# A change to a kernel

A Trainium2 kernel in Tile. Each change is traced through the code before it is run; then its result is given, and at the end why.

## The inputs

From the reference program:

~~~python
kernel_name = 'mk_decoder_preln_d2_seqx_r4_004f61'
~~~

The reference program's inputs, by name, type and shape:

~~~text
x: float32 [32, 100, 256]
ctx_768: float32 [32, 361, 192]
mask_BxS2_bk0: bool [32, 361]
mask_1x1xSxS2_bk0: bool [1, 1, 100, 361]
L0_attn_w_qkv: float32 [256, 768]
L0_attn_w_proj: float32 [256, 256]
L0_xattn_ln_x_g: float32 [192]
L0_xattn_ln_x_b: float32 [192]
L0_xattn_ln_l_g: float32 [256]
L0_xattn_ln_l_b: float32 [256]
L0_xattn_qn_g: float32 [64]
L0_xattn_kn_g: float32 [64]
L0_xattn_Wq: float32 [256, 256]
L0_xattn_Wkv: float32 [512, 192]
L0_xattn_Wlkv: float32 [512, 256]
L0_xattn_Wo: float32 [256, 256]
L0_xattn_bo: float32 [256]
L0_ffn_in_proj_w: float32 [768, 256]
L0_ffn_in_proj_b: float32 [768]
L0_ffn_out_proj_w: float32 [256, 256]
L0_ffn_out_proj_b: float32 [256]
L0_ffn_gate_w: float32 [8, 256]
L0_ffn_gate_b: float32 [8]
L0_ffn_expert_w: float32 [8, 256, 256]
L0_ffn_expert_b: float32 [8, 256]
L0_ffn_ln1_w: float32 [256]
L0_ffn_ln1_b: float32 [256]
L0_ffn_ln2_w: float32 [256]
L0_ffn_ln2_b: float32 [256]
L1_attn_wq: float32 [256, 256]
L1_attn_bq: float32 [256]
L1_attn_wk: float32 [256, 256]
L1_attn_bk: float32 [256]
L1_attn_wv: float32 [256, 256]
L1_attn_bv: float32 [256]
L1_attn_wo: float32 [256, 256]
L1_attn_bo: float32 [256]
L1_attn_w1: float32 [16, 256]
L1_attn_b1: float32 [256]
L1_attn_w2: float32 [256, 16]
L1_attn_b2: float32 [16]
L1_attn_hadamard: float32 [8, 8]
L1_attn_rot: float32 [16, 8, 3]
L1_xattn_ln_gamma: float32 [256]
L1_xattn_ln_beta: float32 [256]
L1_xattn_Wq: float32 [256, 1024]
L1_xattn_Wkv: float32 [192, 2048]
L1_xattn_Wo: float32 [1024, 256]
L1_xattn_bo: float32 [256]
L1_ffn_shared_w1: float32 [1024, 256]
L1_ffn_shared_w2: float32 [256, 1024]
L1_ffn_experts_w1: float32 [8, 1024, 256]
L1_ffn_experts_w2: float32 [8, 256, 1024]
L1_ffn_gate_w: float32 [8, 256]
~~~

## The kernel

This version passes the check below. Parts that the changes do not touch are left out, as marked.

~~~python
from contextlib import ExitStack
import numpy as np
import concourse.bass as bass
import concourse.tile as tile
from concourse import mybir
from concourse.masks import make_identity
from concourse._compat import with_exitstack
F32 = mybir.dt.float32
U8 = mybir.dt.uint8
U32 = mybir.dt.uint32
I32 = mybir.dt.int32
AF = mybir.ActivationFunctionType
ALU = mybir.AluOpType
AX = mybir.AxisListType
P = 128
B, T, D = 32, 100, 256
S2, DC = 361, 192
G = 4
NG = B // G
GT = G * T
H = 16
XH = 4
E = 8
HID = 1024
NTOK = B * T
NCH = NTOK // 128
TILES = (2 * NTOK + E * 127) // 128
ROW = D + E + 1
# ... lines 29 to 43 left out
    at, out = 0, {}
# ... lines 45 to 51 left out
def kernel_body(ctx: ExitStack, tc: tile.TileContext, io: dict, out: bass.AP):
# ... lines 53 to 87 left out
    def bc(ap, axis, n):
        ap = ap.unsqueeze(axis)
        shape = list(ap.shape)
        shape[axis] = n
        return ap.to_broadcast(shape)
# ... lines 93 to 99 left out
    def evac_affine(dst, src, scale=None, bias=None):
# ... lines 101 to 106 left out
        elif scale is None:
            nc.vector.tensor_scalar(dst, src, bias, None, ALU.add)
        elif bias is None:
# ... lines 110 to 177 left out
    xrows = [xpool.tile([T, G, ROW], F32, tag=f"x{g}", name=f"x{g}") for g in range(NG)]
# ... lines 179 to 182 left out
    def open_weights(n, bufs=1):
# ... lines 184 to 204 left out
    for g in range(1, NG):
        load_x(g)
    def heads_attention(pool, w, wo, bias, norm, turn, res, fill):
        qTs, kTs, vas, sms, exs, eTs, backs, oTs, turned_ = {}, {}, {}, {}, {}, {}, {}, {}, {}
        def queries_or_keys(g, m):
# ... lines 210 to 218 left out
            if m < 2:
                for e, keep in enumerate((col("even"), col("odd"))):
# ... lines 221 to 225 left out
                    elif e == 0:
# ... lines 227 to 229 left out
            elif bias is None:
# ... lines 231 to 263 left out
            tok = slice(i * T, (i + 1) * T)
            both = [sc_tile() for _ in range(2)]
            for j in range(4):
                for r in range(4):
                    p0, c, e = 32 * r, j // 2, j % 2
                    nc.tensor.matmul(
                        both[r // 2][:T, r % 2, j * T : (j + 1) * T],
                        qTs[g][p0 : p0 + 32, e, c, tok], kTs[g][p0 : p0 + 32, c, tok],
                        start=True, stop=True,
                    )
            return both
        def masked(s, hf, ps):
            sm = pool.tile([T, 8, T], F32, tag="s", name="s", bufs=3)
            nc.vector.tensor_tensor(
                sm.rearrange("p (r j) k -> p r j k", r=2),
                ps[:T, :, :GT].rearrange("p r (j k) -> p r j k", k=T),
                bc(bc(causal, 1, 4), 1, 2), ALU.add,
            )
            sms[s, hf] = sm
        def lowered(s, hf):
            sm = sms[s, hf]
            nmx = small.tile([T, 8], F32, tag="nmx", name="nmx")
            nc.vector.tensor_reduce(nmx, sm, AX.X, ALU.max, negate=True)
            nc.gpsimd.tensor_tensor(sm, sm, bc(nmx, 2, T), ALU.add)
        def exponentials(s, hf):
            ex = pool.tile([T, 8, T], F32, tag="ex", name="ex", bufs=4)
            nc.scalar.activation(ex, sms.pop((s, hf)), AF.Exp, scale=0.25)
            exs[s, hf] = ex
        def turn_weights(s):
            for r in range(4):
                pt = mm_tile()
                for j in range(4):
                    nc.tensor.transpose(
                        pt[:T, j * T : (j + 1) * T], exs[s, r // 2][:, 4 * (r % 2) + j, :],
                        ident[:T, :T],
                    )
                eT = pool.tile([T, 4, T], F32, tag="eT", name="eT", bufs=5)
                nc.scalar.copy(eT.rearrange("p j q -> p (j q)"), pt[:T, :GT])
                eTs[s, r] = eT
            exs.pop((s, 0)), exs.pop((s, 1))
        def sums(s):
            po = mm_tile()
            for r in range(4):
                for j in range(4):
                    h0 = (8 * (j // 2) + 2 * r + j % 2) * 17
                    nc.tensor.matmul(
                        po[32 * j : 32 * j + 32, r * T : (r + 1) * T], vas[s][:, h0 : h0 + 32],
                        eTs[s, r][:, j, :], start=True, stop=True, tile_position=(0, 32 * j),
                    )
            back = pool.tile([P, GT], F32, tag="back", name="back")
            nc.scalar.copy(back, po[:, :GT])
            backs[s] = back
            vas.pop(s)
        def divided(s):
            pt = mm_tile()
            for r in range(4):
                nc.tensor.transpose(
                    pt[:T, r * P : (r + 1) * P], backs[s][:, r * T : (r + 1) * T], ident
                )
            p3 = pt[:T, :].rearrange("p (h d) -> p h d", d=32)
            rc = small.tile([T, H], F32, tag="rc", name="rc")
            nc.vector.reciprocal(rc, p3[:, :, 16])
            o = pool.tile([T, H, 16], F32, tag="o", name="o")
            nc.vector.tensor_tensor(o, p3[:, :, 0:16], bc(rc, 2, 16), ALU.mult)
            backs[s] = o
        def turn_sums(s):
            pt = mm_tile()
            for c in range(2):
                nc.tensor.transpose(
                    pt[:, c * T : (c + 1) * T],
                    backs[s][:, 8 * c : 8 * c + 8, :].rearrange("p h d -> p (h d)"),
                    ident[:T, :T],
                )
            oT = pool.tile([P, 2, T], F32, tag="oT", name="oT")
            nc.scalar.copy(oT.rearrange("p c t -> p (c t)"), pt[:, : 2 * T])
            oTs[s] = oT
            backs.pop(s)
        def output(s):
            oT = oTs.pop(s)
            ps = mm_tile()
# ... lines 344 to 350 stand in the diff
                queries_or_keys(0, m)
            values(0)
            ps = scores(0)
            for hf in range(2):
# ... lines 355 to 361 stand in the diff
                more = s + 1 < B
                if more:
                    ps = scores(s + 1)
                    masked(s + 1, 0, ps[0])
                if g < NG:
                    if i == 0:
                        turned_[g] = turn(g)
                    for m in ((0,), (1,), (2, 3), ())[i]:
                        queries_or_keys(g, m)
                if i >= 1 and g + 1 < NG:
                    norm(g + 1, i - 1)
                fill(s, 0)
                if 1 <= s <= B:
                    divided(s - 1)
# ... lines 376 to 381 stand in the diff
                if more:
                    lowered(s + 1, 1)
                    values(s + 1)
                if 1 <= s <= B:
                    turn_sums(s - 1)
                if more:
                    exponentials(s + 1, 0)
                if s < B:
                    sums(s)
                fill(s, 2)
                if 1 <= s <= B:
                    output(s - 1)
                if more:
                    exponentials(s + 1, 1)
                fill(s, 3)
    w1 = open_weights(1)
    x0_wa = w1.tile([P, 512], F32, name="x0_wa")
    nc.sync.dma_start(x0_wa, io["x0_wkv"][0:P])
    x0_wb = w1.tile([P, 512], F32, name="x0_wb")
    for e in range(2):
        nc.sync.dma_start(x0_wb[64 * e : 64 * e + 64], io["x0_wkv"][P:DC])
    x0_wl = weight(w1, "x0_wl", D, 768)
    x0_wo = weight(w1, "x0_wo", D, D)
    with tc.tile_pool(name="a0", bufs=2) as pool:
        xns = {}
        def norm(g, part):
            if part == 1:
                xns[g] = stats(xs[g], G, tag="n")
            elif part == 2:
                xn = pool.tile([T, G, D], F32, tag="xn", name="xn")
                centered(xn, xs[g], G, xns[g])
                xns[g] = xn
        def turn_group(g):
            xT = pool.tile([P, 2, GT], F32, tag="xT", name="xT", bufs=3)
            transposed(xT, xns.pop(g), tiles=mm_tile)
            return xT, xT
        def res(s, ps):
            xi = xs[s // G][:, s % G, :]
            nc.vector.tensor_tensor(xi, xi, ps, ALU.add)
        def fill(s, part):
            pass
        fill.steps = 0
        heads_attention(pool, a0_w, a0_wo, None, norm, turn_group, res, fill)
    close_weights(0)
    w2 = open_weights(2)
    f0_w = weight(w2, "f0_w", D, 768)
    f0_wo = weight(w2, "f0_wo", D, D)
    f0_wg = weight(w2, "f0_wg", D, P)
    f0_we = weight(w2, "f0_we", D, E * D)
    f0_eb = plain(w2, "f0_eb", [E, D])
    rope = plain(w2, "rope", [P, 3, T])
    kch = CCH + [(S2, T)]
    NK = S2 + T
    with tc.tile_pool(name="x0", bufs=2) as pool, tc.tile_pool(name="x0p", bufs=1) as fixed:
        cbuf, kbuf, mbuf = [], [], []
        for n in range(2):
            cb = fixed.tile([P, 3, DC], F32, tag=f"cb{n}", name=f"cb{n}")
            nc.gpsimd.memset(cb[96:128, 2, :], 0.0)
            cbuf.append(cb)
            mb = fixed.tile([T, NK], F32, tag=f"mb{n}", name=f"mb{n}")
            nc.gpsimd.memset(mb[:, S2:], 0.0)
            mbuf.append(mb)
        for n in range(3):
            kb = fixed.tile([P, 5, D], F32, tag=f"kb{n}", name=f"kb{n}")
            nc.gpsimd.memset(kb[96:128, 2:5, :], 0.0)
            kbuf.append(kb)
        gains = fixed.tile([P, 1], F32, name="gains")
        nc.vector.tensor_scalar(gains, col("x0_qg"), col("x0_kg"), -0.125, ALU.mult, ALU.mult)
        def latents(g, part):
            if part < 2:
                lns[g] = stats(xs[g], G, twice=True, tag="l", half=part, got=lns.get(g))
            else:
                ln = pool.tile([T, G, D], F32, tag="ln", name="ln", bufs=1)
                centered(ln, xs[g], G, lns[g])
                lns[g] = ln
        def latents_turned(ln):
            lnT = pool.tile([P, 2, GT], F32, tag="lnT", name="lnT")
            transposed(lnT, ln, "x0_lg", "x0_lb", tiles=mm_tile)
            return lnT
        cbs, cns, cTs, kbs, kns, vbs, kTs, exs, eTs, oTs = {}, {}, {}, {}, {}, {}, {}, {}, {}, {}
# ... lines 462 to 558 left out
        def keys_normed(b):
# ... lines 560 to 563 left out
            nc.gpsimd.tensor_tensor(
                kn_.rearrange("p k (h d) -> p (k h) d", d=64),
                kbs.pop(b).rearrange("p k (h d) -> p (k h) d", d=64), bc(rn, 2, 64), ALU.mult,
# ... lines 567 to 632 left out
        def divided(b, c):
# ... lines 634 to 637 left out
            nc.gpsimd.tensor_tensor(ex[:, two], ex[:, two], bc(rc, 2, NK), ALU.mult)
# ... lines 639 to 679 left out
        def at(b, f, *args):
            if 0 <= b < B:
                f(b, *args)
        with in_order():
# ... lines 684 to 688 left out
            latents(0, 1)
            latents(0, 2)
            context_normed(1, 0)
            lnTs[0] = latents_turned(lns.pop(0))
            for n in range(-4, B + 1):
                at(n + 6, context)
                at(n + 2, mask, 0)
                at(n + 2, squares)
                at(n + 1, keys_turned, 0)
                at(n, divided, 1)
                at(n + 1, keys_turned, 1)
                at(n - 1, output)
                at(n + 2, roots)
                at(n + 3, own_keys_values)
                for k in range(4):
                    at(n, turn_weights, k)
                at(n + 5, context_normed, 1)
                if 0 <= n + 4 < B:
                    context_turned(n + 4, 0)()
                g = (n + 4) // G + 1
                if (n + 4) % G == 3 and g < NG:
                    lnTs[g] = latents_turned(lns.pop(g))
                g = (n + 5) // G
                if (n + 5) % G >= 1 and g + 1 < NG:
                    latents(g + 1, (n + 5) % G - 1)
                at(n + 6, context_normed, 0)
                at(n + 2, keys_normed)
                at(n + 2, mask, 1)
                at(n + 3, keys_values, 0)
                at(n + 3, keys_values, 1)
                for c in range(2):
                    at(n + 1, scores, c)
                at(n, sums)
                out_ = context_turned(n + 4, 1) if 0 <= n + 4 < B else None
                at(n + 1, exponentials, 0)
                at(n, sums_out)
                at(n + 1, exponentials, 1)
                if out_:
                    out_()
                at(n + 1, divided, 0)
    def top2(pool, val, n, iota8, np_=T):
        top = small.tile([P, G, 8], F32, tag="top", name="top")
        idx = small.tile([P, G, 8], U32, tag="idx", name="idx")
        idf = small.tile([P, G, 2], F32, tag="idf", name="idf")
        hot = small.tile([P, 2, G, 8], F32, tag="hot", name="hot")
        for i in range(n):
            nc.vector.max(top[:np_, i, :], val[:, i, :])
            nc.vector.max_index(idx[:np_, i, :], top[:np_, i, :], val[:, i, :])
        nc.vector.tensor_copy(idf[:np_, :n, :], idx[:np_, :n, 0:2])
        for k in range(2):
            nc.vector.tensor_tensor(
                hot[:np_, k, :n, :], bc(iota8[:np_], 1, n),
                idf[:np_, :n, k : k + 1].to_broadcast([np_, n, 8]), ALU.is_equal,
            )
        return top, hot
    close_weights(1)
    w3 = open_weights(3)
    a1_w = weight(w3, "a1_w", D, 768)
    a1_wo = weight(w3, "a1_wo", D, D)
    a1_w1 = w3.tile([P, 2, D], F32, name="a1_w1")
    nc.gpsimd.memset(a1_w1, 0.0)
    for r in range(4):
        for e in range(2):
            p0 = 32 * r + 16 * e
            nc.sync.dma_start(a1_w1[p0 : p0 + 16, e, :], io["a1_w1"])
    a1_w2t = plain(w3, "a1_w2t", [16, D])
    a1_b2 = plain(w3, "a1_b2", [16, 1])
    a1_had = plain(w3, "a1_had", [16, 16])
    a1_hadT = plain(w3, "a1_hadT", [16, P])
    a1_rot = plain(w3, "a1_rot", [P, 16])
    a1_im = plain(w3, "a1_im", [P, P])
    a1_sum = plain(w3, "a1_sum", [P, 4, 32])
    a1_sel = plain(w3, "a1_sel", [P, 2, 32])
    with tc.tile_pool(name="f0", bufs=2) as pool:
        xls = {}
        xrTs, xlTs = {}, {}
        def norm(g, part):
            if part == 0:
                xls[g] = stats(xs[g], G, tag="n", shift=True)
            elif part == 1:
# ... lines 769 to 775 stand in the diff
                    ps = mm_tile()
                    for i in range(G):
                        nc.tensor.transpose(
# ... lines 779 to 796 stand in the diff
            xi = xls[s // G][:, s % G, :]
            nc.vector.tensor_tensor(xi, xi, ps, ALU.add)
        x1s, x1Ts, wts, accs = {}, {}, {}, {}
        parts = {}
        wt_dram = dram.tile([NG, E * GT], F32, name="wt_dram")
        def rows_of(g, part):
            xl = xls[g]
            if part == 0:
                nc.gpsimd.tensor_tensor(xl, xl, bc(row("f0_bo"), 1, G), ALU.add)
            elif part == 1:
                parts[g] = stats(xl, G, tag="r", shift=True)
            else:
                x1 = pool.tile([T, G, D], F32, tag="x1", name="x1")
                scaled(x1, xl, G, parts[g])
                x1s[g] = x1
                xls.pop(g)
        def gating(g, part):
            if part == 0:
                x1T = pool.tile([P, 2, GT], F32, tag="x1T", name="x1T")
                transposed(x1T, x1s.pop(g), "f0_ln1w", "f0_ln1b", tiles=mm_tile)
                pg = mm_tile()
                project(
                    pg[:, :GT], [f0_wg[:, c, :] for c in range(2)],
                    [x1T[:, c, :] for c in range(2)],
                )
                lgT = small.tile([E, GT], F32, tag="wtT", name="lgT", bufs=2)
                nc.scalar.activation(lgT, pg[:E, :GT], AF.Identity, bias=col("f0_gb", 0, E))
                x1Ts[g], parts[g] = x1T, lgT
                return
            if part == 1:
                lgT = parts[g]
                pg = mm_tile()
                for i in range(G):
                    nc.tensor.transpose(
                        pg[:T, i * E : (i + 1) * E], lgT[:, i * T : (i + 1) * T], ident[:E, :E]
                    )
                lg = small.tile([T, G, E], F32, tag="lg", name="lg")
                p3 = pg[:T, : G * E].rearrange("p (g e) -> p g e", e=E)
                nmx = small.tile([T, G], F32, tag="nmg", name="nmg")
                nc.vector.tensor_reduce(nmx, p3, AX.X, ALU.max, negate=True)
                nc.vector.tensor_tensor(lg, p3, bc(nmx, 2, E), ALU.add)
                nc.scalar.activation(lg, lg, AF.Exp)
                parts[g] = lg
                return
            lg = parts.pop(g)
            sm = small.tile([T, G], F32, tag="smg", name="smg")
            nc.vector.tensor_reduce(sm, lg, AX.X, ALU.add)
            nc.vector.reciprocal(sm, sm)
            gt = small.tile([T, G, E], F32, tag="gt", name="gt")
            nc.vector.tensor_tensor(gt, lg, bc(sm, 2, E), ALU.mult)
            _, hot = top2(pool, gt, G, row("iota", P))
            wt = small.tile([T, G, E], F32, tag="wt", name="wt")
            nc.vector.tensor_tensor(wt, hot[:T, 0], hot[:T, 1], ALU.add)
            nc.vector.tensor_tensor(wt, wt, gt, ALU.mult)
            wts[g] = [wt]
        def gates_turned(g):
            wt = wts[g][0]
            pw = mm_tile()
            for i in range(G):
                nc.tensor.matmul(
                    pw[:E, i * T : (i + 1) * T], wt[:, i, :], ident[:T, :T],
                    start=True, stop=True,
                )
            wtT = small.tile([E, GT], F32, tag="wtT", name="wtT", bufs=2)
            evac(wtT, pw[:E, :GT])
            nc.sync.dma_start(wt_dram[g].rearrange("(e t) -> e t", e=E), wtT)
            wts[g] = wtT
        wbs, xgs = {}, {}
        def gate(n):
            if n < E * NG:
                g, e = n // E, n % E
                wb = pool.tile([P, GT], F32, tag="wb", name="wb", bufs=3)
                nc.sync.dma_start(
                    wb, wt_dram[g : g + 1, e * GT : (e + 1) * GT].to_broadcast([P, GT])
                )
# ... lines 872 to 878 stand in the diff
            ps = mm_tile()
            at = slice(m * P, (m + 1) * P)
            if i == 0:
                nc.tensor.matmul(ps[:, :GT], f0_eb[:, at], wts[g], start=True, stop=False)
                if m == 0:
                    accs[g] = pool.tile([P, 2, GT], F32, tag="acc", name="acc", bufs=1)
            for e in range(2 * i, 2 * i + 2):
                for k in range(2):
                    nc.tensor.matmul(
                        ps[:, :GT], f0_we[:, k, e * D + m * P : e * D + (m + 1) * P],
                        xgs[E * g + e][:, k, :], start=(i > 0 and e == 2 * i and k == 0),
                        stop=(e == 2 * i + 1 and k == 1),
                    )
            acc = accs[g][:, m, :]
            nc.vector.tensor_tensor(
                acc, ps[:, :GT], x1Ts[g][:, m, :] if i == 0 else acc, ALU.add
            )
            if m == 1:
                xgs.pop(E * g + 2 * i), xgs.pop(E * g + 2 * i + 1)
        def end(g, part):
            if part == 0:
                yo = pool.tile([T, G, D], F32, tag="x1", name="yo")
                acc = accs.pop(g)
                x1Ts.pop(g)
                for i2 in range(2):
                    pt = mm_tile()
                    for i in range(2):
                        for c in range(2):
                            tok = slice((2 * i2 + i) * T, (2 * i2 + i + 1) * T)
                            nc.tensor.transpose(
                                pt[:T, i * D + c * P : i * D + (c + 1) * P], acc[:, c, tok], ident
                            )
                    nc.scalar.copy(
                        yo[:, 2 * i2 : 2 * i2 + 2, :].rearrange("p g d -> p (g d)"), pt[:T, :]
                    )
                x1s[g, "end"] = yo
            elif part == 1:
                parts[g, "end"] = stats(x1s[g, "end"], G, tag="e", shift=True)
            else:
                yo = x1s.pop((g, "end"))
                scaled(yo, yo, G, parts.pop((g, "end")))
                nc.gpsimd.tensor_tensor(yo, yo, bc(row("f0_ln2w"), 1, G), ALU.mult)
                nc.gpsimd.tensor_tensor(yo, yo, bc(row("f0_ln2b"), 1, G), ALU.add)
# ... lines 922 to 947 stand in the diff
        )
    close_weights(2)
    w4 = open_weights(4)
    x1_wq = weight(w4, "x1_wq", D, 1024)
    x1_wa = w4.tile([P, 2048], F32, name="x1_wa")
    nc.sync.dma_start(x1_wa, io["x1_wkv"][0:P])
    x1_wbk = w4.tile([P, 4, P], F32, name="x1_wbk")
    x1_wbv = w4.tile([P, 1024], F32, name="x1_wbv")
    for e in range(2):
        half = slice(64 * e, 64 * e + 64)
        nc.sync.dma_start(
            x1_wbk[half],
            io["x1_wkv"][P:DC, 0:1024].rearrange("p (m e n) -> e p m n", e=2, n=P)[e],
        )
        nc.sync.dma_start(x1_wbv[half], io["x1_wkv"][P:DC, 1024:2048])
    x1_wo = weight(w4, "x1_wo", 1024, D)
    share_psum(sc=3, mm=2)
    with tc.tile_pool(name="a1", bufs=2) as pool, tc.tile_pool(name="a1p", bufs=1) as fixed:
        cs = fixed.tile([P, 2, 16], F32, name="cs")
        for k, shift in enumerate((np.pi / 2, 0.0)):
            a = fixed.tile([P, 16], F32, tag=f"ang{k}", name=f"ang{k}")
            t = fixed.tile([P, 16], F32, tag=f"turns{k}", name=f"turns{k}")
            nc.vector.tensor_scalar(a, a1_rot, 0.5, float(shift), ALU.mult, ALU.add)
            nc.vector.tensor_scalar(
                t, a, float(1 / (2 * np.pi)), 12582912.0, ALU.mult, ALU.add
            )
            nc.vector.tensor_scalar(
                t, t, 12582912.0, float(-2 * np.pi), ALU.subtract, ALU.mult
            )
            nc.vector.tensor_tensor(a, a, t, ALU.add)
            nc.vector.tensor_scalar(a, a, 3.1415925, -3.1415925, ALU.min, ALU.max)
            nc.scalar.activation(cs[:, k], a, AF.Sin)
        w2h = fixed.tile([P, 2, 32], F32, name="w2h")
        nc.gpsimd.memset(w2h, 0.0)
        for c in range(2):
            ps = mm_tile()
            nc.tensor.matmul(
                ps[:, :16], a1_w2t[:, c * P : (c + 1) * P], a1_had, start=True, stop=True
            )
            evac(w2h[:, c, 0:16], ps[:, :16])
        ps = mm_tile()
        nc.tensor.matmul(ps[:, :1], a1_hadT, a1_b2, start=True, stop=True)
        b2h = fixed.tile([P, 1], F32, name="b2h")
        nc.vector.tensor_copy(b2h, ps[:, :1])
        xns, xTs, qks, vms, mos = {}, {}, {}, {}, {}
        def project_group(g, part):
            if part == 0:
                xns[g] = stats(xs[g], G, tag="n")
            elif part == 1:
                xn = pool.tile([T, G, D], F32, tag="xn", name="xn", bufs=1)
                centered(xn, xs[g], G, xns[g])
                xns[g] = xn
            elif part < 4:
                c = part - 2
                if c == 0:
                    xTs[g] = pool.tile([P, 2, GT], F32, tag="xT", name="xT")
                ps = mm_tile()
                for i in range(G):
                    nc.tensor.transpose(
                        ps[:, i * T : (i + 1) * T], xns[g][:, i, c * P : (c + 1) * P],
                        ident[:T, :T],
                    )
                nc.vector.tensor_copy(xTs[g][:, c, :], ps[:, :GT])
            elif part < 8:
                m = part - 4
                if m == 0:
                    qks[g] = pool.tile([P, 2, 2, GT], F32, tag="qk", name="qk")
                ps = mm_tile()
                project(
                    ps[:, :GT], [a1_w[:, k, m * P : (m + 1) * P] for k in range(2)],
                    [xTs[g][:, k, :] for k in range(2)],
                )
                nc.vector.tensor_scalar(
                    qks[g][:, m // 2, m % 2, :], ps[:, :GT],
                    col(("a1_bq", "a1_bk")[m // 2], m % 2), None, ALU.add,
                )
            elif part == 8:
                xm = pool.tile([P, 2, G], F32, tag="xm", name="xm")
                nc.vector.tensor_reduce(
                    xm, xTs[g].rearrange("p c (i t) -> p c i t", t=T), AX.X, ALU.add
                )
                vms[g] = xm
            elif part == 9:
# ... lines 1031 to 1045 left out
                nc.gpsimd.tensor_tensor(own, bc(vm, 3, 32), bc(a1_sel, 2, G), ALU.mult)
# ... lines 1047 to 1057 left out
        def first(g, m, i):
# ... lines 1059 to 1125 left out
        def attend(g, part):
# ... lines 1127 to 1157 left out
            if part == 2:
                nc.gpsimd.tensor_tensor(xs[g], xs[g], bc(row("a1_bo"), 1, G), ALU.add)
# ... lines 1160 to 1172 left out
        with in_order():
            for part in range(11):
                project_group(0, part)
            for n in range(16 * NG + 12):
                g, at = n // 16, n % 16
                if n >= 4 and n - 4 < 16 * NG:
                    second((n - 4) // 16, (n - 4) % 16 // 4, n % 4)
                if g < NG:
                    first(g, at // 4, n % 4)
                for back, f, *args in around[at]:
                    if 0 <= g + back < NG and not (f is rotated and (g + back, *args) not in ys):
# ... lines 1184 to 1200 left out
    pos = w5.tile([T, 2, B], U32, name="pos1")
    base = w5.tile([P, E], F32, name="base1")
    nc.vector.tensor_scalar(base, row("iota", P), float(RG), None, ALU.mult)
    before = w5.tile([T, 2, P], F32, name="before")
# ... lines 1205 to 1209 left out
    gated = {}
    def gating(pool, g, part):
        own = slice(g * G, (g + 1) * G)
        if part == 0:
            gated[g] = stats(xs[g], G, tag="n")
        elif part == 1:
            centered(xs[g], xs[g], G, gated[g])
# ... lines 1217 to 1219 left out
        elif part == 2:
            gT = pool.tile([P, 2, GT], F32, tag="lnT", name="gT", bufs=1)
            transposed(gT, xs[g], tiles=mm_tile)
            gated[g] = gT
        elif part == 3:
            pg = mm_tile()
            for i in range(G):
                project(
                    pg[:T, i * E : (i + 1) * E],
                    [gated[g][:, c, i * T : (i + 1) * T] for c in range(2)],
# ... lines 1230 to 1249 left out
            gated[g] = df, hots, hs, hc, hh
        elif part == 4:
            df, hots, hs, hc, hh = gated[g]
# ... lines 1253 to 1257 left out
            gates = xrows[g][:, :, D : D + E]
            nc.vector.tensor_tensor(gates, hots[:T, 0], bc(g0, 2, E), ALU.mult)
            nc.vector.tensor_tensor(hots[:T, 1], hots[:T, 1], bc(g1, 2, E), ALU.mult)
            nc.vector.tensor_tensor(gates, gates, hots[:T, 1], ALU.add)
        else:
            df, hots, hs, hc, hh = gated.pop(g)
# ... lines 1264 to 1276 left out
            at = w5.tile([T, G, E], F32, tag="at", name="at", bufs=2)
            nc.vector.tensor_tensor(
                at, pl[:T, :n].rearrange("p (i e) -> p i e", e=E), bc(base[:T], 1, G), ALU.add
# ... lines 1280 to 1292 left out
    with tc.tile_pool(name="x1", bufs=2) as pool, tc.tile_pool(name="x1p", bufs=1) as fixed:
# ... lines 1294 to 1306 left out
        some = fixed.tile([T, 2], F32, name="some")
# ... lines 1308 to 1410 left out
        def divided(u):
# ... lines 1412 to 1414 left out
            nc.gpsimd.tensor_tensor(ex, ex, bc(rc, 2, S2), ALU.mult)
# ... lines 1416 to 1489 left out
        NU = 4 * B
        qTs, kTs, vbs, exs, oTs, held, lns, lowered = {}, {}, {}, {}, {}, {}, {}, {}
        def part_of(n):
# ... lines 1493 to 1495 left out
            if g > 0 and 5 <= at < 9:
                gating(pool, g - 1, at - 3)
            if g + 1 < NG:
# ... lines 1499 to 1504 left out
        def norms_of(n):
            g, at = n // 16, n % 16
            if g > 0 and at in (3, 4):
                gating(pool, g - 1, at - 3)
            if g + 1 < NG and at in (5, 6):
                normed(g + 1, at - 5)
        def turn_of(n):
            if n >= 0:
                if n % 4 == 0 and n // 4 + 2 < B:
# ... lines 1514 to 1548 left out
        with in_order():
# ... lines 1550 to 1559 left out
            for part in range(3):
                finish(NG - 1, part)
# ... lines 1562 to 1598 left out
    def get(t):
        xg = blocks.tile([P, ROW], F32, tag="xg", name="xg", bufs=6)
        at = nc.sync.value_load(rows_at[0:1, t : t + 1], min_val=0, max_val=E * RG)
        load = nc.sync.dma_start(xg, sorted_dram[bass.ds(at, P), :])
# ... lines 1603 to 1610 left out
        xgs[t] = xg
    with tc.tile_pool(name="f1s", bufs=2, side="right") as pool, in_order(SP):
        xns_, xTs_, hTs, accs, held = {}, {}, {}, {}, {}
# ... lines 1614 to 1675 left out
        def blocks_of():
# ... lines 1677 to 1680 left out
            first = pool.tile([P, E], F32, tag="first", name="first", bufs=1)
            nc.vector.tensor_scalar(first, iota8, float(RG), None, ALU.mult)
            nc.vector.tensor_tensor(nb, base, first, ALU.subtract)
# ... lines 1684 to 1689 left out
            nc.vector.scalar_tensor_tensor(first, nb, -128.0, first, ALU.mult, ALU.add)
            le = pool.tile([P, TILES, E], F32, tag="le", name="le", bufs=1)
            nc.vector.tensor_tensor(le, bc(iota_f, 2, E), bc(end, 1, TILES), ALU.is_ge)
# ... lines 1693 to 1698 left out
            nc.vector.tensor_tensor(
                onehot, bc(iota8, 1, TILES), bc(ef, 2, E), ALU.is_equal
            )
            nc.vector.tensor_tensor(le, onehot, bc(first, 1, TILES), ALU.mult)
# ... lines 1703 to 1717 left out
        gating(pool, NG - 1, 0)
# ... lines 1719 to 1721 left out
        gating(pool, NG - 1, 1)
# ... lines 1723 to 1725 left out
        for n in range(len(units) + 2):
# ... lines 1727 to 1739 left out
            if n in (4, 8, 12, 14):
                gating(pool, NG - 1, {4: 2, 8: 3, 12: 4, 14: 5}[n])
            if n == 18:
                blocks_of()
            if n >= 16 and n % 2 == 0 and n < 32:
                nc.gpsimd.tensor_copy(pace, hTs[units[n]][0:1, 0:1])
                for k in range(2):
                    b = B - G + (n - 16) // 2
# ... lines 1748 to 1773 left out
    with tc.tile_pool(name="f1u", bufs=2, side="right") as pool, in_order(SP):
# ... lines 1775 to 1785 left out
        def first(t):
# ... lines 1787 to 1799 left out
        def second(t):
            e, hT, xg = experts_.pop(t), hgTs.pop(t), xgs.pop(t)
# ... lines 1802 to 1808 left out
            nc.vector.tensor_tensor(ge, xg[:, D : D + E], onehot[:, t, :], ALU.mult)
# ... lines 1810 to 1812 left out
            nc.gpsimd.indirect_dma_start(
                acc_dram[:, :],
                bass.IndirectOffsetOnAxis(
                    ap=xg[:, D + E : ROW].bitcast(U32), axis=0
# ... lines 1817 to 1819 left out
        for t in range(-2, TILES):
# ... lines 1821 to 1826 left out
            if 0 <= t + 1 < TILES:
                first(t + 1)
# ... lines 1829 to 1847 left out
def _layout(a):
# ... lines 1849 to 1854 left out
    rope = np.stack([cos[:, 0::2].T, sin[:, 0::2].T, sin[:, 1::2].T], axis=1).astype(f)
# ... lines 1856 to 1894 left out
    return {
# ... lines 1896 to 1900 left out
        "causal": causal, "rope": rope, "a1_sel": sel,
# ... lines 1902 to 1923 left out
def kernel(**inputs):
# ... lines 1925 to 1938 left out
    return r.results[0]["out_x"].reshape(B, T, D)
~~~

## The check

Each version is built for the chip and then run in the instruction-level simulator with its race detector on. The run must end, and the outputs must be finite and agree with the reference within bounds. A version can fail by a data race, a semaphore race, a deadlock, NaN or inf, wrong values, a read of memory that it has not written, or a refusal by the build. The simulator fills memory that was never written with NaN and refuses most reads of bytes that still belong to an earlier tile. Tile gives a tile its slot at its first write; tiles of one tag take their slots in the order in which the code first writes them, while other ready work may be reordered; a deadlock over slots is found when the kernel is built.

## Change 1, to the kernel above

~~~diff
--- before.py
+++ after.py
@@ -344,7 +344,7 @@
             project(ps[:T, :D], [oT[:, k, :] for k in range(2)], [wo[:, k, :] for k in range(2)])
             res(s, ps[:T, :D])
         with in_order():
-            for part in range(3):
+            for part in range(4):
                 norm(0, part)
             turned_[0] = turn(0)
             for m in range(4):
@@ -355,7 +355,7 @@
                 masked(0, hf, ps[hf])
                 lowered(0, hf)
                 exponentials(0, hf)
-            for part in range(3):
+            for part in range(4):
                 norm(1, part)
             for s in range(B + 1 + fill.steps):
                 g, i = s // G + 1, s % G
@@ -376,6 +376,8 @@
                 if more:
                     lowered(s + 1, 0)
                     masked(s + 1, 1, ps[1])
+                if i == 3 and g + 1 < NG:
+                    norm(g + 1, 3)
                 if s < B:
                     turn_weights(s)
                 fill(s, 1)
@@ -769,7 +771,7 @@
                 xl = pool.tile([T, G, D], F32, tag="xl", name="xl", bufs=3)
                 scaled(xl, xs[g], G, xls[g])
                 xls[g] = xl
-            else:
+            elif part == 2:
                 xl2 = xls[g].rearrange("p g (d two) -> p g d two", two=2)
                 xlT = xlTs[g] = pool.tile([P, 2, GT], F32, tag="xlT", name="xlT")
                 for c in range(2):
@@ -779,18 +781,19 @@
                             ps[:, i * T : (i + 1) * T], xl2[:, i, :, c], ident[:T, :T]
                         )
                     nc.scalar.copy(xlT[:, c, :], ps[:, :GT])
+            if part == 3:
+                xlT = xlTs[g]
                 xrT = xrTs[g] = pool.tile([P, 2, GT], F32, tag="xrT", name="xrT")
                 xwT = pool.tile([P, 2, GT], F32, tag="xwT", name="xwT", bufs=1)
                 l4, r4, w4 = (
                     x.rearrange("p c (i t) -> p c i t", t=T) for x in (xlT, xrT, xwT)
                 )
-                first = nc.vector if g < 2 else nc.gpsimd
-                first.tensor_tensor(r4, l4, bc(bc(rope[:, 0], 1, G), 1, 2), ALU.mult)
+                nc.vector.tensor_tensor(r4, l4, bc(bc(rope[:, 0], 1, G), 1, 2), ALU.mult)
                 for c in range(2):
-                    nc.gpsimd.tensor_tensor(
+                    nc.vector.tensor_tensor(
                         w4[:, c], l4[:, 1 - c], bc(rope[:, 1 + c], 1, G), ALU.mult
                     )
-                nc.gpsimd.tensor_tensor(xrT, xrT, xwT, ALU.add)
+                nc.vector.tensor_tensor(xrT, xrT, xwT, ALU.add)
         def turn_group(g):
             return xrTs.pop(g), xlTs.pop(g)
         def res(s, ps):
@@ -872,7 +875,8 @@
                 wbs[n] = wb
         def gated(n):
             if n < E * NG:
-                xg = pool.tile([P, 2, GT], F32, tag="xg", name="xg")
+                tag = "xg" if n < 2 * (B - 2 * G) else ("xg", "xlT", "xrT")[(n // 2 + 1) % 3]
+                xg = pool.tile([P, 2, GT], F32, tag=tag, name="xg")
                 nc.vector.tensor_tensor(xg, x1Ts[n // E], bc(wbs.pop(n), 1, 2), ALU.mult)
                 xgs[n] = xg
         def experts(g, i, m):
@@ -922,26 +926,36 @@
                 nc.gpsimd.tensor_tensor(xs[g], xs[g], yo, ALU.add)
         def fill(s, part):
             g, i = s // G, s % G
+            n = 2 * (s - 2 * G - 1)
+            if part % 3 == 0:
+                upto = n + part // 3 + 1
+                if s >= B:
+                    upto += 2
+                if s < B + G:
+                    upto = min(upto, E * (NG - 1) - 1)
+                while done[0] <= min(upto, loads[0] - 1):
+                    gated(done[0])
+                    done[0] += 1
+                    gates()
             if 1 <= g <= NG:
                 for at, f, *args in (
                     (3, rows_of, 0), (4, rows_of, 1), (6, rows_of, 2), (9, gating, 0),
-                    (10, gating, 1), (12, gating, 2), (14, gates_turned),
+                    (10, gating, 1), (11, gating, 2), (14, gates_turned),
                 ):
                     if 4 * i + part == at:
                         f(g - 1, *args)
                         if at == 14:
-                            for n in range(3 if g == 1 else 1):
-                                gate(E * (g - 1) + n)
+                            stored[0] = E * g
+                            gates()
             if 3 <= g and i == 1 and part in (0, 1, 3):
                 end(g - 3, part)
-            n = 2 * (s - 2 * G - 1)
             if part in (1, 2) and 0 <= n < E * NG:
                 experts(n // E, n % E // 2, part - 1)
-            n += part // 3 + 1
-            if part % 3 == 0 and 0 <= n < E * NG:
-                gated(n)
-                if n % E != 5:
-                    gate(n + 3)
+        done, loads, stored = [0], [0], [0]
+        def gates():
+            while loads[0] < min(done[0] + 3, stored[0]):
+                gate(loads[0])
+                loads[0] += 1
         fill.steps = 2 * G + 1
         heads_attention(
             pool, f0_w, f0_wo, ("f0_bq", "f0_bk", "f0_bv"), norm, turn_group, res, fill
~~~

### Trace

1. Hunks in order.
(a) Two prologue loops become `range(4)`, for `norm(0, part)` and `norm(1, part)`.
(b) The main loop gains `norm(g + 1, 3)` at `i == 3`, after `masked(s + 1, 1, ps[1])`.
(c) f0's `norm` splits: part 2 fills `xlT`, part 3 fills `xrT` and `xwT`, with GpSimd operations moved to the Vector engine.
(d) `gated` draws its tile from tag `xg`, `xlT` or `xrT`.
(e) `fill` moves the gated work to its start with counters `done`, `loads`, `stored`. `gating` part 2 moves from 12 to 11, and `gates()` issues the `wb` loads.

2. Part 3 in the a0 block. Its `norm` has only `part == 1` and `elif part == 2`, so parts 0 and 3 fall through and do nothing. The added calls are harmless there.

3. Part 3 in f0. Does `xlTs[g]` exist first? In the prologue part 2 runs just before part 3. In the loop, at `i == 3`, `norm(g + 1, i - 1)` is part 2 and comes earlier in the same trip. At s=3, g=1, group 2 gets both parts. At s=23, g=6, group 7 gets both. At s=27, g=7, `g + 1 < NG` stops both. `turn_group` pops `xrTs` at the next trip's `i == 0` (s=4 for group 2), after part 3. The order holds.

4. Operand legality of the moved operations. `r4`, `l4`, `w4` and `rope` are SBUF F32, all starting at partition 0, so the Trainium skill's VectorE hazard of two SBUF inputs in different quadrants does not arise. The first multiply already ran on Vector for g < 2, with the same access pattern. `w4[:, c]`, `l4[:, 1 - c]` and the broadcast rope are a smaller three-dimensional form of it. `xrT + xwT` in place has output equal to one input, element for element. Tile supplies the waits between these operations, including the wait on the ACT copies that write `xlT`.

5. Slots of `xlT` and `xrT` in the main stage, two each. Group 2's `xlT` is written at s=3 into group 0's slot. Group 0's values are last taken by `values(3)`, issued at s=2. `queries_or_keys` of group 0 runs in the prologue, so its `xrT` slot is also free. Group 7 is written at s=23 into group 5's slot, whose last values are `values(23)`, issued at s=22. `xwT` has one buffer and is consumed within part 3. No wait points forward.

6. Gated schedule, by hand, with n = 2(s − 9).
At s=7 part 2: `stored` is 8 and `gates()` loads 0, 1, 2.
At s=8 part 3: n=−2, upto=0, so `gated(0)` runs and load 3 is issued.
At s=9 part 0: upto=1, so `gated(1)` runs. `experts` at parts 1 and 2 then find `xgs[0]` and `xgs[1]`.
At s=9 part 3: upto=2; the slot of tile 0 was last read by `experts` at part 2. This is the intended two-slot rhythm.

7. Group boundary. At s=11 part 0, `gated(5)` makes done 6, loads min(9, 8) = 8. At part 2 `stored` becomes 16, and loads becomes 9. At part 3 `gated(6)` proceeds. At s=12 part 3, `gated(8)` needs loads above 8, which holds. `x1Ts[1]` was set by `gating` part 0 at s=10 and `wt_dram` group 1 was stored at s=11, before any load of it. Since `done <= loads - 1` and loads never pass `stored`, no key can be missing.

8. The tail, where upto grows by 2.
s=31: done ends at 47, loads at 50 (`stored` 56).
s=32 part 0: n=46, upto 49, so 47, 48, 49 run; part 3 runs 50.
s=33: 51, then 52. s=34: 53, then 54.
s=35: 55 at part 0; part 3 is capped at 55. `stored` becomes 64 at part 2, loads 59.
s=36: 56, 57, then 58. s=37: 59, then 60. s=38: 61, then 62. s=39: 63.
`experts` reads n and n+1 at s = 9 + n/2, always after those numbers are done: 54, 55 at s=36; 62, 63 at s=40. `gated(56)` needs `x1Ts[7]`, set at s=34.

9. Tags in the tail. From n=48 the index is (n//2 + 1) % 3.
48, 49 → `xlT`; 50, 51 → `xrT`; 52, 53 → `xg`; 54, 55 → `xlT`; 56, 57 → `xrT`; 58, 59 → `xg`; 60, 61 → `xlT`; 62, 63 → `xrT`. All shapes are `[P, 2, GT]` F32, so no slot grows.
Does a slot still hold a live tile whose last reader is issued later? Group 6's `xlT` ends with `values(27)` at s=26, and group 7's with `values(31)` at s=30; 48 and 49 come at s=32. Group 7's `xrT` ends with its queries and keys at s=26; 50 and 51 come at s=32 and 33. These last uses rest on the `values` and query calls in the printed loop; the bodies of `values` and of part of `queries_or_keys` are left out.
52 reuses 46, read at s=32 parts 1 and 2, and is written at part 3 of s=33. 54 reuses 48, read at s=33, written s=34. 56 reuses 50, read at s=34, written s=36. 58 reuses 52, read at s=35, written s=36. 60 reuses 54, read at s=36, written at s=37 part 3. 62 reuses 56, read at s=37, written s=38. Every second member follows likewise, so the slot cycle does not close.

10. `wb`, three buffers. Load n requires n < done + 3, so `gated(n - 3)` is already issued when load n is. At s=32, before `gated(47)`, loads is 50, so 48 and 49 are already in. Load 50 waits only for 47. At the end loads is bounded by `stored` = 64, matching the guard in `gate`. No load is skipped or repeated, and `wbs.pop(n)` is called once for each n.

11. `gating` part 2 at 11, which is i=2 part 3. Part 1 ran at 10 and left `lg` in `parts[g]`; nothing between replaces that key. `gates_turned` reads `wts[g][0]` at 14. `experts` of an older group uses its own key. The shared tag `wtT` still goes lgT, wtT alternately; wtT of group 7 is written at s=35, and that of group 5 was last read by `experts` at s=29.

12. `acc` has one buffer. `end(g - 3, 0)` runs at part 0 of the trip whose part 1 opens the next group's `acc`, as s=41 for group 7 after `experts` at s=40. The early gated tiles do not touch `acc`. `done`, `loads`, `stored` and `gates` are bound before `heads_attention` calls `fill`.

13. Weighing. No printed line shows a lost order, a missing key or changed arithmetic. The riskiest new access is `gated(49)` taking group 7's `xlT` slot at s=32; it is closed by `if more: ... values(s + 1)`, whose last call is at s=30. Remaining doubt lies in left-out bodies and the builder's slot check. The forecast is a pass.

Verdict before the run: it passes the check (chance of passing: 84 in 100).

### Result

The version passed the check. It also gave the right result on a Trainium2 chip.

## Why change 1 passed

A near version deadlocked:

~~~text
DeadlockException: Deadlock detected!
Tile xg_14608 (needed by I-14609, InstTensorTensor from kernel.py::880) is waiting for a slot of tag 'xg' (without tag= or offset=, a tile's tag is its name) of pool 'f0' (bufs=2); all of that tag's slots are held by xg_14600, xg_14604.
Tile wb_14610 (needed by I-14611, InstDMACopy from kernel.py::872) is waiting for a slot of tag 'wb' (without tag= or offset=, a tile's tag is its name) of pool 'f0' (bufs=3); all of that tag's slots are held by wb_14588, wb_14602, wb_14606.
If the tiles on a line above must be live at the same time, raise bufs= for their tag or give some of them another tag.
  line 1947, in kernel: with tile.TileContext(nc) as tc:
~~~

From that version to this one:

~~~diff
--- before.py
+++ after.py
@@ -876,5 +876,5 @@
         def gated(n):
             if n < E * NG:
-                tag = "xg" if n < 2 * (B - 2 * G) else ("xg", "xlT", "xrT")[n // 2 % 3]
+                tag = "xg" if n < 2 * (B - 2 * G) else ("xg", "xlT", "xrT")[(n // 2 + 1) % 3]
                 xg = pool.tile([P, 2, GT], F32, tag=tag, name="xg")
                 nc.vector.tensor_tensor(xg, x1Ts[n // E], bc(wbs.pop(n), 1, 2), ALU.mult)
@@ -934,9 +934,8 @@
                 if s < B + G:
                     upto = min(upto, E * (NG - 1) - 1)
-                while done[0] <= min(upto, E * NG - 1):
+                while done[0] <= min(upto, loads[0] - 1):
                     gated(done[0])
-                    if done[0] % E != 5:
-                        gate(done[0] + 3)
                     done[0] += 1
+                    gates()
             if 1 <= g <= NG:
                 for at, f, *args in (
@@ -947,11 +946,15 @@
                         f(g - 1, *args)
                         if at == 14:
-                            for k in range(3 if g == 1 else 1):
-                                gate(E * (g - 1) + k)
+                            stored[0] = E * g
+                            gates()
             if 3 <= g and i == 1 and part in (0, 1, 3):
                 end(g - 3, part)
             if part in (1, 2) and 0 <= n < E * NG:
                 experts(n // E, n % E // 2, part - 1)
-        done = [0]
+        done, loads, stored = [0], [0], [0]
+        def gates():
+            while loads[0] < min(done[0] + 3, stored[0]):
+                gate(loads[0])
+                loads[0] += 1
         fill.steps = 2 * G + 1
         heads_attention(
~~~

The riskiest place is s=32, part 0. There `upto` becomes 46+0+1+2 = 49, so `gated` runs for 47, 48 and 49 before `experts` for 46 and 47, which come in parts 1 and 2 of the same trip. Tag `xg` has two slots, held by 46 and 47.

The near version's `n // 2 % 3` gives 0 for 48, so 48 asks for `xg`. Its message fits: `xg_14600` and `xg_14604` would be 46 and 47, and `xg_14608` is 48. `wb_14588`, `wb_14602`, `wb_14606` would be gates 48, 49 and 50, with `wb_14610` (51) waiting for 48. Likely the cycle closes because the `m == 1` experts follow `turn_sums(31)` on TensorE, which needs `divided(31)` on VectorE, queued behind 48.

`(n // 2 + 1) % 3` sends 48 and 49 to `xlT`, whose last use by group 7 is `values(31)` at s=30. 52 reaches `xg` only at s=33, part 3, after the readers of 46. The rule, that when all slots of a tag are held their last readers must not all depend on work queued behind the new tile's write, comes from the message and the code.

The near loop would also issue `gate(57)` at s=34, before group 7's `wt_dram` store at s=35; `stored` prevents that. Not run.

The trace in hindsight. The forecast was right. Steps 8 and 9 decided it: 48 and 49 at s=32 take `xlT`, and 52 waits until s=33. One step weighs the wrong tile. Step 11 sets group 7's `wtT` against "that of group 5 was last read by `experts` at s=29"; that number is right, but group 5's tile is not the slot's last holder before group 7. Under `bufs=2`, with lgT and wtT alternating, the tile two before group 7's wtT is group 6's, read by `experts` at s=33; s=35 is still later. Step 9 rested on the left-out bodies of `values` and `queries_or_keys`; the pass settles its doubt about slots when built.

To carry over. When work is moved ahead of its consumers and borrows other tags' slots, find the first trip that runs ahead, and check that its tag's slots have their last readers already issued, including the phase of a rotating tag index.
